# A change to a kernel

A Trainium2 kernel in raw Bass. Each change is traced through the code before it is run; then its result is given, and at the end why.

## The inputs

From the reference program:

~~~python
kernel_name = 'mk_decoder_preln_d2_seqx_r4_d5b6ad'
~~~

The reference program's inputs, by name, type and shape:

~~~text
x: float32 [4, 512, 256]
ctx_512: float32 [4, 1024, 128]
L0_attn_Wq: float32 [256, 256]
L0_attn_bq: float32 [256]
L0_attn_Wk: float32 [256, 256]
L0_attn_bk: float32 [256]
L0_attn_Wv: float32 [256, 256]
L0_attn_bv: float32 [256]
L0_xattn_Wk: float32 [256, 256]
L0_xattn_bk: float32 [256]
L0_xattn_Wq: float32 [256, 256]
L0_xattn_bq: float32 [256]
L0_xattn_Wv: float32 [256, 256]
L0_xattn_bv: float32 [256]
L0_xattn_Wck: float32 [128, 256]
L0_xattn_bck: float32 [256]
L0_xattn_Wcq: float32 [256, 256]
L0_xattn_bcq: float32 [256]
L0_xattn_Wcv: float32 [128, 256]
L0_xattn_bcv: float32 [256]
L0_xattn_Wp: float32 [256, 256]
L0_xattn_bp: float32 [256]
L0_ffn_weight: float32 [256, 256]
L0_ffn_bias: float32 [256]
L1_attn_W_qkv: float32 [256, 768]
L1_attn_b_qkv: float32 [768]
L1_attn_W_out: float32 [256, 256]
L1_attn_b_out: float32 [256]
L1_attn_w_sur: float32 [256]
L1_attn_b_sur: float32 []
L1_attn_threshold: float32 []
L1_xattn_ln1_g: float32 [256]
L1_xattn_ln1_b: float32 [256]
L1_xattn_ln2_g: float32 [256]
L1_xattn_ln2_b: float32 [256]
L1_xattn_a1_wq: float32 [16, 256, 32]
L1_xattn_a1_wk: float32 [16, 256, 32]
L1_xattn_a1_wv: float32 [16, 256, 32]
L1_xattn_a1_li1_w: float32 [512, 256]
L1_xattn_a1_li1_b: float32 [256]
L1_xattn_a1_lnx_g: float32 [256]
L1_xattn_a1_lnx_b: float32 [256]
L1_xattn_a1_lny_g: float32 [256]
L1_xattn_a1_lny_b: float32 [256]
L1_xattn_a1_ln3_g: float32 [256]
L1_xattn_a1_ln3_b: float32 [256]
L1_xattn_a1_li2_w: float32 [256, 1024]
L1_xattn_a1_li2_b: float32 [1024]
L1_xattn_a1_li3_w: float32 [1024, 256]
L1_xattn_a1_li3_b: float32 [256]
L1_xattn_a2_wq: float32 [16, 256, 32]
L1_xattn_a2_wk: float32 [16, 128, 32]
L1_xattn_a2_wv: float32 [16, 128, 32]
L1_xattn_a2_li1_w: float32 [512, 256]
L1_xattn_a2_li1_b: float32 [256]
L1_xattn_a2_lnx_g: float32 [256]
L1_xattn_a2_lnx_b: float32 [256]
L1_xattn_a2_lny_g: float32 [128]
L1_xattn_a2_lny_b: float32 [128]
L1_xattn_a2_ln3_g: float32 [256]
L1_xattn_a2_ln3_b: float32 [256]
L1_xattn_a2_li2_w: float32 [256, 1024]
L1_xattn_a2_li2_b: float32 [1024]
L1_xattn_a2_li3_w: float32 [1024, 256]
L1_xattn_a2_li3_b: float32 [256]
L1_ffn_Wg: float32 [256, 8]
L1_ffn_bg: float32 [8]
L1_ffn_W1: float32 [8, 256, 1024]
L1_ffn_b1: float32 [8, 1024]
L1_ffn_W2: float32 [8, 1024, 256]
L1_ffn_b2: float32 [8, 256]
~~~

## The kernel

This version passes the check below. Parts that the changes do not touch are left out, as marked.

~~~python
from contextlib import ExitStack, contextmanager
import concourse.bass as bass
from concourse import mybir
F32 = mybir.dt.float32
BF16 = mybir.dt.bfloat16
U32 = mybir.dt.uint32
ALU = mybir.AluOpType
ACT = mybir.ActivationFunctionType
AX = mybir.AxisListType
P = 128
B, T, C = 4, 512, 256
TC, CC = 1024, 128
QT, KT, CT = T // P, C // P, TC // P
H, J = 16, 4
HG, W = H // J, 32
D16 = C // H
BANK = 512
EPS = 1e-5
# ... lines 19 to 22 left out
GRID_MAX = 7.5
MAGIC = 12582912.0
def build(nc, dram, out):
    ctx = ExitStack()
    with ctx:
        ctx.enter_context(nc.allow_non_contiguous_dma(reason="bias vectors to columns, once"))
        psum = ctx.enter_context(nc.psum_tensor("psum", [P, 8, BANK], F32))
        x5 = nc.dram_tensor("x_after_layers", [B, P, QT, C], F32, kind="Internal").ap()
        ident = ctx.enter_context(nc.sbuf_tensor("ident", [P, P], F32))
        nhalf = ctx.enter_context(nc.sbuf_tensor("nhalf", [P, QT * QT], F32))
# ... lines 33 to 40 left out
def stage(nc, tag, *names):
    with ExitStack() as s:
        sems = [s.enter_context(nc.semaphore(f"{tag}_{n}")) for n in names]
        with nc.Block() as block:
            yield (block, *sems)
        nums = sorted(x.num for x in sems)
        while nums:
# ... lines 48 to 59 stand in the diff
    def on_vector(dve, then, i=0, src=src, row=None):
        if row is not None:
            row(0)
        for t in range(n):
            if row is not None and t + 1 < n:
                row(t + 1)
            if row is not None:
# ... lines 67 to 72 left out
        dve.tensor_scalar(eps_var[:, 0:n], mv[:, 0:n, 1], EPS, None, ALU.add).then_inc(var_ready, 1)
        dve.wait_ge(rstd_ready, i + 1)
    def on_pool(pool, i=0):
        pool.wait_ge(var_ready, i + 1)
        pool.tensor_tensor(rstd[:, 0:n], eps_var[:, 0:n], nhalf[:, 0:n], ALU.pow).then_inc(rstd_ready, 1)
    return on_vector, on_pool
def decoder_layers(nc, es, dram, x5, psum, ident, nhalf, b1c):
    def sb(name, shape, dt=F32):
        return es.enter_context(nc.sbuf_tensor(name, shape, dt))
# ... lines 82 to 91 left out
    wBp = sb("wBp", [P, HG, C])
    colB, colQK = sb("colB", [P, 2, HG]), sb("colQK", [P, 4, HG])
    wC = sb("wC", [P, KT, C])
# ... lines 95 to 102 left out
    R = {n: rows[:, i, :] for i, n in enumerate(
# ... lines 104 to 121 left out
    x, xa, xo = (sb(n, [P, QT, C]) for n in ("x", "xa", "xo"))
    x_pair, c_all = sb("x_pair", [P, 4, T]), sb("c_pair", [P, 2 * TC + 8])
    c_pair = c_all[:, 0:2 * TC].rearrange("p (a n) -> p a n", a=2)
    xh = x_pair[:, 0:2, :].rearrange("p a (b n) -> p (a b) n", n=C)
    xT = x_pair[:, 2:4, :]
    cT, cnT = c_pair[:, 0:1, :], c_pair[:, 1:2, :]
    yT = sb("yT", [P, HG, T])
    stack = sb("stack", [P, 16384], BF16)
    vbig_all, prob_all = sb("vbig", [P, CT * H * W + 8]), sb("prob", [P, 8 * T + 16])
    vbig = vbig_all[:, 0:CT * H * W]
# ... lines 132 to 136 left out
    stats, mv = sb("stats", [P, CT, 6]), sb("mv", [P, CT, 2])
    eps_var, rstd = sb("eps_var", [P, CT]), sb("rstd", [P, CT])
    small, inverse = sb("small", [P, 32]), sb("inverse", [P, QT * J])
    yT2 = yT[:, KT:2 * KT, :]
    work = stack[:, :].bitcast(F32)
    hT = work[:, 0:FT * T].rearrange("p (f n) -> p f n", f=FT)
    V = vbig[:, 0:QT * H * W].rearrange("p (k n) -> p k n", k=QT)
# ... lines 144 to 150 left out
    def load_qkv(eng, i):
# ... lines 152 to 156 left out
        for w, n in ((w1q, "wq"), (w1k, "wk"), (w1v, "wv")) if i == 1 else ((w2q, "wq"),):
            s = dram[f"L1_xattn_a{i}_{n}"].rearrange("h (k p) d -> k p h d", p=P)
            for k in range(w.shape[1]):
                eng.dma_start(w[:, k, :].rearrange("p (h d) -> p h d", d=W), s[k]).then_inc(slot_loaded[i], 16)
# ... lines 161 to 166 left out
    def load_context(eng, which):
        eng.dma_start(context[:, :, :], dram["ctx_512"][which].rearrange("o (t p) c -> p (o t) c", p=P)).then_inc(rows_in, 16)
    def load_x(eng, which):
        eng.dma_start(x[:, :, :], dram["x"][which].rearrange("o (t p) c -> p (o t) c", p=P)).then_inc(rows_in, 16)
    def load_rows(eng, which):
        load_x(eng, which)
# ... lines 173 to 201 stand in the diff
    vectors, expert_biases = yT[0:n_cols, 0, 0:P], yT[0:NE * FT, 1, 0:P]
    unpadded = [work[:, 1024 + i * KT * C:1024 + (i + 1) * KT * C].rearrange("p (k n) -> p k n", k=KT) for i in range(4)]
    n_late = [0]
    with stage(nc, "start", "blanked", "cleared", "shaped", "zeroed", "linear_in", "small_in", "small_turned", "columns",
               "raw_in", "bias_in", "dc", "quant", "turned") as (
            block, blanked, cleared, shaped, zeroed, linear_in, small_in, small_turned, columns,
            raw_in, bias_in, dc, quant, turned):
# ... lines 209 to 213 left out
        def _(sp):
            def late(dst, src):
                sp.dma_start(dst, src).then_inc(loads, 16)
                n_late[0] += 1
            sp.dma_start(xa[:, 0:KT, :], dram["L0_ffn_weight"].rearrange("(k p) n -> p k n", p=P)).then_inc(linear_in, 16)
# ... lines 219 to 287 left out
        def _(dve):
            then = chained(dve, dc)
            dve.memset(columns_in, 0.0).then_inc(blanked, 1)
            dve.memset(ident[:, :], 1.0).then_inc(cleared, 1)
            dve.memset(avg[:, :], float(H) / 128.0).then_inc(cleared, 1)
            dve.memset(prob[:, 2, 0, 0:P], FAR).then_inc(cleared, 1)
            dve.memset(prob[:, 2, 1, 0:P], -BIG).then_inc(cleared, 1)
            dve.memset(ones_f[:, :], 1.0)
            dve.memset(minus_one[:, :], -1.0)
# ... lines 297 to 305 stand in the diff
            dve.tensor_copy(identb[:, :], ident[:, :])
            dve.tensor_copy(hide_below[:, :], prob[:, 2, 0, 0:P])
            dve.tensor_copy(hide_above[:, :], prob[:, 2, 1, 0:P])
# ... lines 309 to 312 left out
            dve.tensor_tensor(colB[:, 0, :], colB[:, 0, :], colB[:, 1, :], ALU.add)
        @block.tensor
        def _(pe):
# ... lines 316 to 318 left out
            pe.transpose(psum[:, KT + 1, 0:NE * FT], expert_biases, ident[0:NE * FT, 0:NE * FT]).then_inc(small_turned, 1)
            pe.wait_ge(quant, 1)
# ... lines 321 to 324 left out
    def keep_running(pe, times, bank, at=3 * P):
        for _ in range(times):
            pe.matmul(psum[:, bank, at:at + P], ident[:, :], ident[:, :], start=True, stop=True, skip_group_check=True)
    def norm(tag, src, dst=None, turns=(), gain=None, n=QT, width=C, also=None, first=None, more=(), idle=(0, 0),
             beside=None):
        kts = width // P
        passes = [(src, dst, gain)] + list(more)
        jobs, before, loading = first or ((), None, None)
        names = ("dc", "var_ready", "rstd_ready", "normed", "turned", "raw_turned", "summed", "made",
                 "prepared", "pc", "beside_summed")
        with stage(nc, tag, *names) as (block, dc, var_ready, rstd_ready, normed, turned, raw_turned,
# ... lines 336 to 340 left out
                def _(sp):
                    loading(sp)
            @block.gpsimd
            def _(pool):
                if before is not None:
                    before(pool, chained(pool, pc))
                    pool.sem_inc(prepared, 1)
                for i in range(len(passes)):
                    on_pool(pool, i)
            @block.vector
            def _(dve):
# ... lines 352 to 361 left out
                for i, (src_, dst_, gain_) in enumerate(passes):
# ... lines 363 to 367 left out
                    for t in range(n):
                        ins = dve.tensor_scalar(dst_[:, t, :], src_[:, t, :], mv[:, t, 0:1], rstd[:, t:t + 1],
# ... lines 370 to 428 left out
    def products(tag, jobs, before=None, start_wait=None, storing=None):
# ... lines 430 to 454 left out
            def _(act):
                evacuate(act, "act")
            @block.vector
            def _(dve):
                if before is not None:
                    dve.wait_ge(prepared, 1)
                evacuate(dve, "dve")
            @block.gpsimd
            def _(pool):
                if before is not None:
                    before(pool, chained(pool, pc))
                    pool.sem_inc(prepared, 1)
            if storing is not None:
                @block.sync
                def _(sp):
                    for t in range(QT):
                        sp.wait_ge(dve_free, t + 1)
                        storing(sp, t).then_inc(stored, 16)
                    sp.wait_ge(stored, 16 * QT)
    ROWS = 96
    def into_rows(dst, resid, lhs, w, n=C):
        jobs = []
        for t in range(QT):
            pairs = [(lhs[:, k, t * P:(t + 1) * P], w[:, k, :]) for k in range(w.shape[1])]
            def f(eng, bank, t=t):
                return eng.tensor_tensor(dst[:, t, :], bank, resid[:, t, :], ALU.add)
            jobs.append(("dve", pairs, n, f))
        return jobs
    def add_rows(dst, *parts):
        def before(pool, then):
            for part in parts:
                for t in range(QT):
                    p_ = part[:, t, :] if len(part.shape) == 3 else part
                    ins = pool.tensor_tensor(dst[:, t, :], dst[:, t, :], p_, ALU.add)
                then(ins)
        return before
# ... lines 491 to 505 left out
    def whole_heads(tag, q, k, v, V, n_keys, QTg, KTg, MQ, MK, anti=False, wait=None, loading=None, terms=None):
        (wq, srcQ), (wk, srcK), wv = q, k, v
        kts, halves, scale = n_keys // P, n_keys // BANK, W ** -0.5
# ... lines 509 to 516 left out
        first = of_group(0)
# ... lines 518 to 524 left out
        BEHIND = 4
# ... lines 526 to 553 left out
        before = list(range(n_before))
# ... lines 555 to 577 left out
        with stage(nc, tag, "projected", "taken", "split_by_pool", "stored", "placed_a", "placed_b", "measured", "freed",
# ... lines 579 to 768 left out
            def _(dve):
# ... lines 770 to 805 left out
                for n, (g, kt) in enumerate(steps):
# ... lines 807 to 809 left out
                    if g and s < 4:
# ... lines 811 to 814 left out
                        then(dve.reciprocal(rs[:, part], rs[:, part]))
                        if s == 3:
                            dve.tensor_tensor(yT[:, g - 1, :], ob[:, :], rs[:, :], ALU.mult).then_inc(divided, 1)
                    if s == kts - 1 and g + 1 < HG:
                        dve.wait_ge(weighed, n + 1)
# ... lines 820 to 826 stand in the diff
        units = [(t, j, h) for t in range(QT) for j in range(J) for h in range(halves)]
        NU, nm = len(units), QT * J
        def of_group(g):
# ... lines 830 to 832 left out
        first, twos = of_group(0), kts // 2
        jobs = first + of_group(1) + of_tiles(0, twos // 2) + of_group(2) + of_group(3) + of_tiles(twos // 2, twos)
        if ready:
            first = [("q", 0, 0)]
# ... lines 837 to 839 left out
        BEHIND = 4
        quads = [(t, h) for t in range(QT) for h in range(halves)]
        events = [("quad", 0, u) for u in range(len(quads))]
        for g in range(1, HG):
            mine = [("one", g, u) for u in range(NU)]
            behind = BEHIND if g > 1 else 0
# ... lines 846 to 872 left out
        before = list(range(n_before))
# ... lines 874 to 898 left out
        with stage(nc, tag, "projected", "taken", "split_by_pool", "stored", "placed_a", "placed_b", "measured", "freed",
# ... lines 900 to 923 left out
            def _(pe):
# ... lines 925 to 945 left out
                def event(i):
# ... lines 947 to 956 left out
                    if kind == "quad":
# ... lines 958 to 964 left out
                        for j in range(J):
                            r = W * j
                            last = pe.matmul(psum[:, b0 + j, 0:n], QTg[r:r + W, g, t * P:(t + 1) * P],
                                             KTg[r:r + W, g, h * BANK:h * BANK + n], start=not causal, stop=True,
                                             skip_group_check=True)
# ... lines 970 to 977 left out
                    pe.matmul(ring(i)[:, 0:n], MQ[0:ROWS, g % 2, j, t * P:(t + 1) * P],
                              MK[0:ROWS, g % 2, j, h * BANK:h * BANK + n], start=not causal, stop=True,
                              skip_group_check=True).then_inc(measured, 1)
# ... lines 981 to 1023 left out
                pe.wait_ge(taken, len(jobs))
# ... lines 1025 to 1027 left out
                for n, (g, kt) in enumerate(steps):
                    if n + 1 < len(steps):
                        score(n + 1)
                    if kt == 1 and g:
# ... lines 1032 to 1045 stand in the diff
            def _(act):
                act.preload_act_table_set("natural_log_exp_and_others")
                def keys_to_high(g):
                    if g >= 3:
                        act.wait_ge(stored, 64 * (g - 2))
                    for h in range(halves):
                        act.copy(high("k", g, h), whole("k", g, h)).then_inc(keys_high, 1)
                for i, (kind, g, h) in enumerate(jobs):
                    act.wait_ge(projected, i + 1)
                    bank = bank_of(i)
                    if kind == "v":
# ... lines 1057 to 1059 left out
                        last.then_inc(taken, 1)
# ... lines 1061 to 1065 left out
                    if g == 0:
                        act.activation(whole(kind, g, h), bank, ACT.Identity, bias=bias).then_inc(taken, 1)
# ... lines 1068 to 1071 left out
                    act.activation(high(kind, g, h), bank, ACT.Identity, bias=bias).then_inc(taken, 1)
                    if ready and g == 1:
                        keys_to_high(1)
                for n, (g, kt) in enumerate(steps):
                    q0 = first_query(kt)
                    for p in range(2):
# ... lines 1078 to 1081 left out
                        act.activation(prob[:, i % 4, :, q0:T], psum[:, 2 * p:2 * p + 2, q0:T], ACT.Exp,
                                       scale=scale).then_inc(exped, 1)
            @block.gpsimd
            def _(pool):
                pool.memset(pad[:, :, :], 0.0).then_inc(pads_zero, 1)
                for kind, g, h in splits:
                    if ready and kind == "k":
                        pool.wait_ge(keys_high, (g - 1) * halves + h + 1)
                    else:
# ... lines 1091 to 1096 stand in the diff
                            i = 2 * n + p
                            pool.wait_ge(exped, i + 1)
                            d = prob[:, i % 4, :, kt * P:(kt + 1) * P]
                            pool.affine_select(d, d, [[0, 2], [1, P]], ALU.is_ge, 0.0, base=0,
                                               channel_multiplier=-1).then_inc(masked, 1)
            @block.vector
            def _(dve):
                then = chained(dve, dc)
                def event(i):
                    kind, g, u = events[i]
                    dve.wait_ge(measured, i + 1)
                    if kind == "turn":
                        dve.tensor_tensor(QTg[:, g, :], QTg[:, g, :], ring(i), ALU.add).then_inc(freed, 1)
                        return
                    if kind == "quad":
# ... lines 1112 to 1114 left out
                        dve.tensor_reduce(found[:, c:c + J], psum[:, b0:b0 + 4, 0:keys_of(t)], AX.X, ALU.max).then_inc(freed, 1)
# ... lines 1116 to 1130 left out
                dve.memset(V[:, :, :].rearrange("p t (h w) -> p (t h) w", w=W)[:, :, D16:W], 1.0).then_inc(pads_one, 1)
                for ev in before + early:
                    event(ev)
                for n, (g, kt) in enumerate(steps):
# ... lines 1135 to 1138 left out
                    if kt == 3 and g:
                        divide(dve, then, g - 1, spread_in, divided, 0, add)
                    for ev in during[n][1]:
                        event(ev)
                    if kt == kts - 1:
                        dve.wait_ge(weighed, n + 1)
# ... lines 1145 to 1150 stand in the diff
                             start=True, stop=True, skip_group_check=True)
        last.then_inc(gathered, 1)
    def invert(dve, g, gathered, inverted):
        dve.wait_ge(gathered, g + 1)
        dve.reciprocal(inverse[:, :], psum[:, 6 + g % 2, 0:QT * J]).then_inc(inverted, 1)
        dve.wait_ge(inverted, 2 * g + 1)
        dve.tensor_copy(rs.rearrange("p (m w) -> p m w", w=W),
                        inverse[:, :].unsqueeze(2).to_broadcast([P, QT * J, W])).then_inc(inverted, 1)
# ... lines 1159 to 1164 left out
    def divide(dve, then, g, spread_in, divided, g0=0, add=None):
        bank = psum[:, 6 + g % 2, :]
        dve.wait_ge(spread_in, g + 1)
        if add is None:
            dve.tensor_tensor(yT[:, g0 + g, :], ob[:, :], bank, ALU.mult).then_inc(divided, 1)
        else:
            then(dve.tensor_tensor(ob[:, :], ob[:, :], bank, ALU.mult))
            dve.scalar_tensor_tensor(yT[:, g0 + g, :], ob[:, :], add[:, g0 + g:g0 + g + 1],
                                     yT[:, g0 + g, :], ALU.add, ALU.add).then_inc(divided, 1)
        dve.wait_ge(divided, g + 1)
    e = Shared()
# ... lines 1176 to 1182 stand in the diff
        dram, hT, ident, into_rows, load_qkv
    e.mlp_loaded, e.nc, e.norm, e.ob, e.gather_sums, e.invert, e.spread_inverses, e.divide, e.identb = \
        mlp_loaded, nc, norm, ob, gather_sums, invert, spread_inverses, divide, identb
    e.mv, e.eps_var, e.rstd = mv, eps_var, rstd
# ... lines 1187 to 1190 left out
    e.parts2, e.prob, e.products, e.psum,  e.quantise, e.stats, e.hide_below = \
        parts2, prob, products, psum, quantise, stats, hide_below
    e.q_stack, e.rs, e.rscale, e.scal, e.scale, e.slot_loaded, e.sm, e.small = \
        q_stack, rs, rscale, scal, scale, slot_loaded, sm, small
    e.vbig, e.w1k, e.w1q, e.w1v, e.w2k = \
# ... lines 1196 to 1198 left out
    e.wBp, e.wBq, e.wBv, e.wC, e.wD, e.wDo, e.w_li1 = \
        wBp, wBq, wBv, wC, wD, wDo, w_li1
    e.w_li2, e.w_li3, e.w_sur, e.work, e.x, e.x5, e.xT = \
        w_li2, w_li3, w_sur, work, x, x5, xT
    e.xa, e.xh, e.xo, e.yT, e.yT2 = \
# ... lines 1204 to 1207 left out
    e.x_pair, e.c_all, e.vbig_all, e.prob_all, e.parts_all = x_pair, c_all, vbig_all, prob_all, parts_all
# ... lines 1209 to 1212 left out
        def _(sp):
            sp.wait_ge(slot_loaded[0], 48)
            sp.wait_ge(rows_in, 32)
def batch(e, b):
    nc, dram, psum, R, Ccol, ident = e.nc, e.dram, e.psum, e.R, e.Ccol, e.ident
    x, xh, xa, xo, xT, yT2, yT = e.x, e.xh, e.xa, e.xo, e.xT, e.yT2, e.yT
    one = bass.ds(b, 1)
    following = bass.ds((b + 1) & (B - 1), 1)
# ... lines 1221 to 1227 stand in the diff
    work, stack = e.work, e.stack
    e.whole_heads("e1", (e.w1q, xT), (e.w1k, yT2), e.w1v, e.V, T,
                  work[:, 0:2048].rearrange("p (g n) -> p g n", g=HG), work[:, 2048:4096].rearrange("p (g n) -> p g n", g=HG),
                  stack[:, 8192:12288].rearrange("p (s j n) -> p s j n", s=2, j=J),
                  stack[:, 12288:16384].rearrange("p (s j n) -> p s j n", s=2, j=J),
                  anti=True, wait=(e.slot_loaded[1], 96), loading=lambda sp: e.load_qkv(sp, 2))
    clear(nc, e.slot_loaded[1])
    mlp_unit(e, 1, xa, then_norms=((R["L1_xattn_ln2_g"], R["L1_xattn_ln2_b"]),
# ... lines 1236 to 1243 left out
    mlp_unit(e, 2, xa, storing=lambda sp, t: sp.dma_start(x5[:, t, :], xa[:, t, :]), following=following)
def clear(nc, sem):
    nc.all_engine_barrier(sems_to_clear=range(sem.num, sem.num + 1))
def load_mlp(e, eng, i):
    eng.dma_start(e.w_li2[:, :, :], e.dram[f"L1_xattn_a{i}_li2_w"].rearrange("(k p) n -> p k n", p=P)).then_inc(e.mlp_loaded, 16)
    eng.dma_start(e.w_li3[:, :, :], e.dram[f"L1_xattn_a{i}_li3_w"].rearrange("(k p) n -> p k n", p=P)).then_inc(e.mlp_loaded, 16)
def twice_normed(e, first, gain, turns):
    nc, psum, ident, x, xh, xa = e.nc, e.psum, e.ident, e.x, e.xh, e.xa
    stats, mv, eps_var, rstd = e.stats, e.mv, e.eps_var, e.rstd
    jobs, row, _none = first
    N = 2 * P
    HALVES = ((0, 1), (2, 3))
    with stage(nc, "Do", "prepared", "joined", "added", "dc", "var_ready", "rstd_ready", "normed", "turned") as (
# ... lines 1257 to 1273 left out
        def _(act):
            for h in range(2):
                act.wait_ge(turned, h + 1)
                for target, g, b_ in turns:
                    for k in range(KT):
                        act.activation(target[:, k, h * N:(h + 1) * N], psum[:, h, k * N:(k + 1) * N], ACT.Identity,
                                       bias=b_[:, k:k + 1], scale=g[:, k:k + 1])
        @block.gpsimd
        def _(pool):
            for t in range(QT):
                pool.tensor_tensor(x[:, t, :], x[:, t, :], row, ALU.add).then_inc(prepared, 1)
            for h in range(2):
                s = slice(2 * h, 2 * h + 2)
                for i in range(2):
                    pool.wait_ge(var_ready, 2 * h + i + 1)
                    pool.tensor_tensor(rstd[:, s], eps_var[:, s], e.nhalf[:, 0:2], ALU.pow).then_inc(rstd_ready, 1)
        @block.vector
        def _(dve):
            then = chained(dve, dc)
            def join(t):
                dve.wait_ge(joined, t + 1)
                dve.wait_ge(prepared, t + 1)
                jobs[t][1](dve, psum[:, 4 + t, 0:C]).then_inc(added, 1)
                dve.wait_ge(added, t + 1)
                return dve.bn_stats(stats[:, t, :], x[:, t, :])
            def variance(h, factor, shift):
                for t in HALVES[h]:
                    last = dve.bn_aggr(mv[:, t, :], stats[:, t, :])
                then(last)
                s = slice(2 * h, 2 * h + 2)
                dve.tensor_scalar(eps_var[:, s], mv[:, s, 1], factor, shift, ALU.mult, ALU.add).then_inc(var_ready, 1)
# ... lines 1305 to 1318 left out
            def normalise(h):
                dve.wait_ge(rstd_ready, 2 * h + 2)
                for t in HALVES[h]:
                    dve.tensor_scalar(xh[:, t, :], xa[:, t, :], mv[:, t, 0:1], rstd[:, t:t + 1],
                                      ALU.subtract, ALU.mult).then_inc(normed, 1)
# ... lines 1324 to 1333 left out
def mlp_unit(e, i, target, storing=None, then_norms=None, following=None):
    nc, psum, ident, R, Ccol = e.nc, e.psum, e.ident, e.R, e.Ccol
    a = f"L1_xattn_a{i}_"
    w_li1, xo, xa, xh, xT, hT, yT = e.w_li1[i - 1], e.xo, e.xa, e.xh, e.xT, e.hT, e.yT
    stats, mv, eps_var, rstd = e.stats, e.mv, e.eps_var, e.rstd
    ln3_g, ln3_b, li2_b = Ccol[a + "ln3_g"], Ccol[a + "ln3_b"], Ccol[a + "li2_b"]
    N = 2 * P
    HALVES = ((0, 1), (2, 3))
# ... lines 1342 to 1344 left out
    FALL = (2, 3, 4, 5)
    parts = [xa, R[a + "li3_b"]] + ([e.x] if i == 2 else [])
# ... lines 1347 to 1377 left out
            def join(t):
                for k in range(HG):
                    if k == HG - 1:
                        pe.wait_ge(yT_in, t + 1)
                    last = pe.matmul(psum[:, t, 0:C], yT[:, k, t * P:(t + 1) * P], w_li1[:, k, :],
                                     start=(k == 0), stop=(k == HG - 1))
                last.then_inc(joined, 1)
            def turn(h, round_, bank):
                pe.wait_ge(normed, QT * round_ + 2 * h + 2)
                for k in range(KT):
                    for t in HALVES[h]:
                        c = k * N + t % 2 * P
                        last = pe.transpose(psum[:, bank, c:c + P], xh[:, t, k * P:(k + 1) * P], ident[:, :])
                last.then_inc(turned, 1)
# ... lines 1392 to 1459 left out
            def inverse_root(n, h):
                pool.wait_ge(var_ready, n)
                s = slice(2 * h, 2 * h + 2)
                pool.tensor_tensor(rstd[:, s], eps_var[:, s], e.nhalf[:, 0:2], ALU.pow).then_inc(rstd_ready, 1)
# ... lines 1464 to 1487 left out
            def join(t):
                dve.wait_ge(joined, t + 1)
                dve.wait_ge(prepared, t + 1)
                dve.tensor_tensor(xo[:, t, :], psum[:, t, 0:C], xo[:, t, :], ALU.add).then_inc(added, 1)
                dve.wait_ge(added, t + 1)
                return dve.bn_stats(stats[:, t, :], xo[:, t, :])
            def variance(h):
                for t in HALVES[h]:
                    last = dve.bn_aggr(mv[:, t, :], stats[:, t, :])
                then(last)
                s = slice(2 * h, 2 * h + 2)
                dve.tensor_scalar(eps_var[:, s], mv[:, s, 1], EPS, None, ALU.add).then_inc(var_ready, 1)
            def normalise(n, h, src):
                dve.wait_ge(rstd_ready, n)
                for t in HALVES[h]:
                    dve.tensor_scalar(xh[:, t, :], src[:, t, :], mv[:, t, 0:1], rstd[:, t:t + 1],
                                      ALU.subtract, ALU.mult).then_inc(normed, 1)
# ... lines 1505 to 1544 left out
    nc, psum, ident, x, xh, xT = e.nc, e.psum, e.ident, e.x, e.xh, e.xT
    qkv = e.vbig[:, 0:QT * 3 * C].rearrange("p (t n) -> p t n", t=QT)
    context, cn, cT, cnT = e.context, e.normed_context, e.cT, e.cnT
    N = 2 * P
    HALVES = ((0, 1), (2, 3))
    stats = e.scr[:, 0:6 * QT].rearrange("p (t s) -> p t s", s=6)
    mv = e.scr[:, 32:32 + 2 * QT].rearrange("p (t s) -> p t s", s=2)
    eps_var, rstd = e.scr[:, 48:48 + QT], e.scr[:, 64:64 + QT]
    parts = [(t, n0, n) for t in range(QT) for n0, n in ((0, 2 * C), (2 * C, C))]
# ... lines 1554 to 1586 left out
        def _(act):
            act.wait_ge(raw_turned, 1)
            act.copy(cT.rearrange("p k (a n) -> p (k a) n", n=BANK), psum[:, 6:8, :]).then_inc(raw_in, 1)
            for h in range(2):
                act.wait_ge(turned, h + 1)
                act.copy(xT[:, :, h * N:(h + 1) * N], psum[:, h, :].rearrange("p (k n) -> p k n", k=KT)).then_inc(xT_in, 1)
            act.wait_ge(cn_turned, 1)
            act.activation(cnT.rearrange("p k (a n) -> p (k a) n", n=BANK), psum[:, 6:8, :], ACT.Identity,
                           bias=affine[1][:, 0:1], scale=affine[0][:, 0:1])
        @block.gpsimd
        def _(pool):
            for h in range(2):
                s = slice(2 * h, 2 * h + 2)
                pool.wait_ge(var_ready, h + 1)
                pool.tensor_tensor(rstd[:, s], eps_var[:, s], e.nhalf[:, 0:2], ALU.pow).then_inc(rstd_ready, 1)
            pool.wait_ge(var_ready, 3)
            pool.tensor_tensor(e.rstd[:, 0:CT], e.eps_var[:, 0:CT], e.nhalf[:, 0:CT], ALU.pow).then_inc(rstd_ready, 1)
# ... lines 1604 to 1615 left out
            def normalise(h):
                dve.wait_ge(rstd_ready, h + 1)
                for t in HALVES[h]:
                    dve.tensor_scalar(xh[:, t, :], x[:, t, :], mv[:, t, 0:1], rstd[:, t:t + 1],
                                      ALU.subtract, ALU.mult).then_inc(normed, 1)
# ... lines 1621 to 1647 left out
def landmark_attention(e):
    nc, psum, x, ident = e.nc, e.psum, e.x, e.ident
# ... lines 1650 to 1662 left out
    HALVES = ((0, 1), (2, 3))
# ... lines 1664 to 1669 left out
    with stage(nc, "Asm", "keyed", "keys_by_act", "keys_by_dve", "maxed", "exped", "dc", "soft", "turned", "copied", "lm", "lm_in", "k2",
# ... lines 1671 to 1675 left out
        def _(sp):
            sp.wait_ge(e.loads, 16 * e.n_late)
            e.load_kv(sp)
        @block.vector
        def _(dve):
# ... lines 1681 to 1696 left out
            for t in range(QT):
                ins = dve.tensor_tensor(k3[:, t, :], half(t, 1), half(t, 2), ALU.mult)
# ... lines 1699 to 1774 left out
def standard_attention(e):
    x, xT, V, Vc = e.x, e.xT, e.V, e.Vc
    work, stack, colQK, psum = e.work, e.stack, e.colQK, e.psum
    ready = 2
    def late_values(pe, summed):
        for a in range(ready):
            for i in range(2):
                last = pe.matmul(psum[:, 4 + a, i * C:(i + 1) * C], e.cT[:, 0, (CT - 2 * ready + 2 * a + i) * P:(CT - 2 * ready + 2 * a + i + 1) * P],
                                 e.wBcv[:, 0, :], start=True, stop=True)
            last.then_inc(summed, 1)
    def take_late_values(act, summed):
        for a in range(ready):
            act.wait_ge(summed, a + 1)
            for i in range(2):
# ... lines 1789 to 1794 stand in the diff
                   stack[:, 12288:16384].rearrange("p (s j n) -> p s j n", s=2, j=J), causal=True)
# ... lines 1796 to 1856 stand in the diff
    raw = e.prob[:, :, :, :].rearrange("p a b n -> p (a b n)")[:, 0:QT * 2 * C].rearrange("p (t n) -> p t n", t=QT)
    rawv = raw.rearrange("p t (i h d) -> p t i h d", i=2, d=D16)
    square = [xo[:, 2 * i:2 * i + 2, :].rearrange("p a n -> p (a n)") for i in range(2)] + \
        [e.cT[:, 0, i * 2 * C:(i + 1) * 2 * C] for i in range(2)]
    imp, spike = e.small[:, 0:4], e.small[:, 4:8]
    nmin, root, small_c, small_s, big_c, big_s = (e.vbig[:, VW + i * NV:VW + (i + 1) * NV] for i in range(6))
# ... lines 1863 to 1968 left out
        def _(sp):
            e.load_qkv(sp, 1)
# ... lines 1971 to 2181 left out
    jobs = []
    for t in range(QT):
        pairs = [(e.yT[:, g, t * P:(t + 1) * P], e.wDo[:, g, :]) for g in range(HG)]
        def f(eng, bank, t=t):
# ... lines 2186 to 2188 left out
NTL, TL = B * T * 2 // 256 + NE - 1, 256
def mixture(nc, es, dram, x5, out, psum, ident, nhalf, b1c):
    def sb(name, shape, dt=F32):
        return es.enter_context(nc.sbuf_tensor(name, shape, dt))
    NT = B * QT
# ... lines 2194 to 2214 left out
    count_u, counted = sb("count_u", [P, 24], U32), sb("counted", [P, 24])
# ... lines 2216 to 2219 left out
    stats, mv = sb("mstats", [P, NT, 6]), sb("mmv", [P, NT, 2])
    eps_var, rstd = sb("mev", [P, NT]), sb("mrstd", [P, NT])
# ... lines 2222 to 2236 left out
        def _(sp):
            for b in range(B):
                sp.dma_start(xs[:, b * QT:(b + 1) * QT, :], x5[b]).then_inc(batch_in[b], 16)
            sp.dma_start(wg[:, :, :], dram["L1_ffn_Wg"].rearrange("(k p) n -> p k n", p=P)).then_inc(in_, 16)
            sp.dma_start(bg[:, :], dram["L1_ffn_bg"].partition_broadcast(P)).then_inc(in_, 16)
            sp.dma_start(b2s[:, :], dram["L1_ffn_b2"]).then_inc(in_, 16)
            sp.wait_ge(in_, 16 * 3)
# ... lines 2244 to 2276 left out
            def normalise(b):
                dve.wait_ge(rstd_ready, b + 1)
                for t in range(b * QT, (b + 1) * QT):
                    dve.tensor_scalar(xn[0][:, t, 0:C], xs[:, t, :], mv[:, t, 0:1], rstd[:, t:t + 1],
                                      ALU.subtract, ALU.mult).then_inc(normed, 1)
# ... lines 2282 to 2398 left out
        def _(act):
            act.wait_ge(ready, 1)
            act.activation(ex[:, :, :], lg[:, :, :], ACT.Exp).then_inc(exped, 1)
            for i in range(4):
                act.wait_ge(turned, i + 1)
                act.copy(combT[:, i * T:(i + 1) * T], psum[0:NE, i, :]).then_inc(exped, 1)
# ... lines 2405 to 2423 left out
        def _(pool):
            pool.wait_ge(placed, 1)
            pool.wait_ge(cleared, n_cleared)
            for t in range(NT):
                for i in range(2):
                    pool.indirect_dma_start(out=x_sorted[:, :], out_offset=bass.IndirectOffsetOnAxis(
                        ap=pos[:, i, t:t + 1], axis=0), in_=xn[i][:, t, :], in_offset=None).then_inc(sent, 16)
# ... lines 2431 to 2470 left out
        def _(pool):
            for t in range(NTL):
                for a in range(halves):
                    pool.wait_ge(yready, halves * t + a + 1)
                    pool.indirect_dma_start(out=y_rows[:, :], out_offset=bass.IndirectOffsetOnAxis(
                        ap=xg[:, t % XS, a, C + 1:C + 2].bitcast(U32), axis=0), in_=yg[:, t % 2, a, :],
                        in_offset=None).then_inc(y_out[t % 2], 16)
# ... lines 2478 to 2558 left out
def kernel(**inputs):
# ... lines 2560 to 2564 left out
    for name, a in inputs.items():
# ... lines 2566 to 2569 left out
        dram[name] = nc.dram_tensor(f"in_{name}", a.shape, mybir.dt.from_np(a.dtype), kind="ExternalInput").ap()
# ... lines 2571 to 2574 left out
~~~

## The check

Each version is built for the chip and then run in the instruction-level simulator with its race detector on. The run must end, and the outputs must be finite and agree with the reference within bounds. A version can fail by a data race, a semaphore race, a deadlock, NaN or inf, wrong values, a read of memory that it has not written, or a refusal by the build. The simulator fills memory that was never written with NaN and refuses most reads of bytes that still belong to an earlier tile.

## Change 1, to the kernel above

~~~diff
--- before.py
+++ after.py
@@ -48,12 +48,13 @@
             n = next((i for i, v in enumerate(nums) if v != nums[0] + i), len(nums))
             nc.all_engine_barrier(sems_to_clear=range(nums[0], nums[0] + n))
             nums = nums[n:]
-def chained(eng, sem):
-    count = [0]
+def chained(eng, sem, behind=0, count=None):
+    count = [0] if count is None else count
     def then(ins):
         count[0] += 1
         ins.then_inc(sem, 1)
-        eng.wait_ge(sem, count[0])
+        if count[0] > behind:
+            eng.wait_ge(sem, count[0] - behind)
     return then
 def norm_stats(nc, tag, src, stats, mv, rstd, eps_var, nhalf, n, sems):
     chain, var_ready, rstd_ready = sems
@@ -173,29 +174,43 @@
         load_context(eng, which)
     def spread(v):
         return v.partition_broadcast(P)
-    def quantise(dve, then, src, n, a, b_, c_, amax, scale, rscale):
-        nb = n * C // 32
-        s3 = src.rearrange("p t (b e) -> p (t b) e", e=32)
-        a3 = a.rearrange("p t (b e) -> p (t b) e", e=32)
-        wide3 = [P, nb, 32]
-        then(dve.tensor_reduce(amax, s3, AX.X, ALU.max, apply_absolute_value=True))
-        then(dve.tensor_scalar(scale, amax, 1.0 / GRID_MAX, 1e-30, ALU.mult, ALU.max))
-        then(dve.reciprocal(rscale, scale))
-        then(dve.tensor_tensor(a3, s3, rscale.unsqueeze(2).to_broadcast(wide3), ALU.mult))
-        then(dve.tensor_tensor(b_, a, a, ALU.mult))
-        dve.tensor_scalar(c_, b_, 4.0, -4.0, ALU.is_ge, ALU.mult)
-        then(dve.tensor_scalar(src, b_, 16.0, -2.0, ALU.is_ge, ALU.mult))
-        then(dve.scalar_tensor_tensor(b_, c_, 8.0, src, ALU.add, ALU.add))
-        then(dve.tensor_scalar(c_, c_, -1.0 / 32.0, 0.125, ALU.mult, ALU.add))
-        then(dve.scalar_tensor_tensor(c_, src, -0.125, c_, ALU.mult, ALU.add))
-        then(dve.tensor_tensor(a, a, b_, ALU.mult))
-        then(dve.tensor_scalar(src, a, MAGIC, None, ALU.add))
-        then(dve.tensor_scalar(src, src, MAGIC, None, ALU.subtract))
-        then(dve.tensor_tensor(b_, src, a, ALU.subtract))
-        then(dve.tensor_scalar(b_, b_, 0.5, None, ALU.is_ge))
-        then(dve.tensor_tensor(src, src, b_, ALU.subtract))
-        then(dve.tensor_tensor(src, src, c_, ALU.mult))
-        then(dve.tensor_tensor(s3, s3, scale.unsqueeze(2).to_broadcast(wide3), ALU.mult))
+    def quantise(dve, then, parts, done):
+        def blocks(v):
+            return v.rearrange("p t (b e) -> p (t b) e", e=32)
+        def per_block(v, n):
+            return v.unsqueeze(2).to_broadcast([P, n * C // 32, 32])
+        for src, n, a, b_, c_, amax, scale, rscale in parts:
+            then(dve.tensor_reduce(amax, blocks(src), AX.X, ALU.max, apply_absolute_value=True))
+        for src, n, a, b_, c_, amax, scale, rscale in parts:
+            then(dve.tensor_scalar(scale, amax, 1.0 / GRID_MAX, 1e-30, ALU.mult, ALU.max))
+        for src, n, a, b_, c_, amax, scale, rscale in parts:
+            then(dve.reciprocal(rscale, scale))
+        for src, n, a, b_, c_, amax, scale, rscale in parts:
+            then(dve.tensor_tensor(blocks(a), blocks(src), per_block(rscale, n), ALU.mult))
+        for src, n, a, b_, c_, amax, scale, rscale in parts:
+            then(dve.tensor_tensor(b_, a, a, ALU.mult))
+        for src, n, a, b_, c_, amax, scale, rscale in parts:
+            then(dve.tensor_scalar(c_, b_, 4.0, -4.0, ALU.is_ge, ALU.mult))
+        for src, n, a, b_, c_, amax, scale, rscale in parts:
+            then(dve.tensor_scalar(src, b_, 16.0, -2.0, ALU.is_ge, ALU.mult))
+        for src, n, a, b_, c_, amax, scale, rscale in parts:
+            then(dve.scalar_tensor_tensor(b_, c_, 8.0, src, ALU.add, ALU.add))
+        for src, n, a, b_, c_, amax, scale, rscale in parts:
+            then(dve.tensor_scalar(c_, c_, 1.0 / 32.0, -0.125, ALU.mult, ALU.add))
+        for src, n, a, b_, c_, amax, scale, rscale in parts:
+            then(dve.scalar_tensor_tensor(c_, src, 0.125, c_, ALU.mult, ALU.add))
+        for src, n, a, b_, c_, amax, scale, rscale in parts:
+            then(dve.tensor_tensor(a, a, b_, ALU.mult))
+        for src, n, a, b_, c_, amax, scale, rscale in parts:
+            then(dve.tensor_scalar(src, a, MAGIC, None, ALU.add))
+        for src, n, a, b_, c_, amax, scale, rscale in parts:
+            then(dve.scalar_tensor_tensor(b_, src, MAGIC, a, ALU.subtract, ALU.subtract))
+        for src, n, a, b_, c_, amax, scale, rscale in parts:
+            then(dve.scalar_tensor_tensor(src, b_, 0.5, src, ALU.is_ge, ALU.subtract))
+        for src, n, a, b_, c_, amax, scale, rscale in parts:
+            then(dve.scalar_tensor_tensor(src, src, MAGIC, c_, ALU.add, ALU.mult))
+        for src, n, a, b_, c_, amax, scale, rscale in parts:
+            dve.tensor_tensor(blocks(src), blocks(src), per_block(scale, n), ALU.mult).then_inc(done, 1)
     amax, scale, rscale = (ob[:, i * 32:(i + 1) * 32] for i in range(3))
     n_rows = n_cols + 6 * HG
     columns_in = yT[0:n_rows, 0, 0:P]
@@ -297,9 +312,9 @@
             dve.memset(ones_b[:, :], 1.0)
             dve.memset(nhalf[:, :], -0.5)
             dve.wait_ge(linear_in, 16)
-            quantise(dve, then, xa[:, 0:KT, :], KT, xo[:, 0:KT, :], xh[:, 0:KT, :],
-                     work[:, 0:KT * C].rearrange("p (t n) -> p t n", t=KT), amax[:, 0:16], scale[:, 0:16], rscale[:, 0:16])
-            dve.sem_inc(quant, 1)
+            quantise(dve, then, [(xa[:, 0:KT, :], KT, xo[:, 0:KT, :], xh[:, 0:KT, :],
+                                  work[:, 0:KT * C].rearrange("p (t n) -> p t n", t=KT),
+                                  amax[:, 0:16], scale[:, 0:16], rscale[:, 0:16])], quant)
             dve.wait_ge(shaped, 5)
             strips = ident[:, :].rearrange("p (j w) -> p j w", w=W)
             dve.tensor_copy(pads_of[:, :], strips[:, :, D16])
@@ -820,7 +835,8 @@
                         if g:
                             dve.wait_ge(divided, g)
                         dve.tensor_copy(ob[:, :], psum[:, 6, :]).then_inc(values_lifted, 1)
-    def narrow_heads(tag, q, k, v, V, n_keys, QTg, KTg, MQ, MK, causal=False, add=None, ready=0):
+    def narrow_heads(tag, q, k, v, V, n_keys, QTg, KTg, MQ, MK, causal=False, add=None, ready=0,
+                     next_products=(), beside=None):
         (wq, bq, srcQ), (wk, bk, srcK), wv = q, k, v
         kts, halves, scale = n_keys // P, n_keys // BANK, D16 ** -0.5
         steps = [(g, kt) for g in range(HG) for kt in range(kts)]
@@ -1032,14 +1048,25 @@
                         gather(g - 1)
                     for ev in during[n][0]:
                         event(ev)
+                    if g == HG - 1 and kt >= 4:
+                        if kt == 4 and next_products:
+                            pe.wait_ge(divided, HG - 1)
+                        for t, k in next_products[2 * kt - 8:2 * kt - 6]:
+                            join_attention(pe, t, k)
                     weigh(n)
                     if kt == 2 and g:
                         spread_inverses(pe, g - 1, inverted, spread_in)
                     for ev in during[n][1]:
                         event(ev)
-                keep_running(pe, 3, 3)
+                for t, k in next_products[8:10]:
+                    join_attention(pe, t, k)
+                if not next_products:
+                    keep_running(pe, 3, 3)
                 gather(HG - 1)
-                keep_running(pe, 2, 3)
+                for t, k in next_products[10:]:
+                    join_attention(pe, t, k)
+                if not next_products:
+                    keep_running(pe, 2, 3)
                 spread_inverses(pe, HG - 1, inverted, spread_in)
                 keep_running(pe, 6, 3)
             @block.scalar
@@ -1091,6 +1118,8 @@
                         pool.wait_ge(taken, jobs.index((kind, g, h)) + 1)
                     pool.tensor_tensor(middle(kind, g, h), whole(kind, g, h), high(kind, g, h),
                                        ALU.subtract).then_inc(split_by_pool, 1)
+                if beside is not None:
+                    beside(pool)
                 if causal:
                     for n, (g, kt) in enumerate(steps):
                         for p in range(2):
@@ -1145,6 +1174,9 @@
                         dve.tensor_copy(ob[:, :], psum[:, 6 + g % 2, :]).then_inc(lifted, 1)
                 invert(dve, HG - 1, gathered, inverted)
                 divide(dve, then, HG - 1, spread_in, divided, 0, add)
+    def join_attention(pe, t, k):
+        return pe.matmul(psum[:, 4 + t // 2, t % 2 * C:(t % 2 + 1) * C], yT[:, k, t * P:(t + 1) * P], wBp[:, k, :],
+                         start=(t % 2 == 0 and k == 0), stop=(k == HG - 1), skip_group_check=True)
     def gather_sums(pe, g, gathered):
         for t in range(QT):
             last = pe.matmul(psum[:, 6 + g % 2, t * J:(t + 1) * J], ob[:, t * P:(t + 1) * P], pads_of[:, :],
@@ -1176,7 +1208,7 @@
     e.Ccol, e.R, e.ROWS, e.V, e.Vc, e.add_rows, e.amax = \
         Ccol, R, ROWS, V, Vc, add_rows, amax
     e.whole_heads, e.stack, e.colQK, e.nhalf, e.minus_one = whole_heads, stack, colQK, nhalf, minus_one
-    e.keep_running = keep_running
+    e.keep_running, e.join_attention = keep_running, join_attention
     e.narrow_heads, e.avg, e.bA, e.bD, e.cT, e.cnT, e.colB = \
         narrow_heads, avg, bA, bD, cT, cnT, colB
     e.dram, e.hT, e.ident, e.into_rows, e.load_qkv = \
@@ -1221,7 +1253,9 @@
     a2 = "L1_xattn_a2_"
     beginning(e, (Ccol[a2 + "lny_g"], Ccol[a2 + "lny_b"]))
     landmark_attention(e)
-    last_products = hyperbolic_attention(e, fp6_linear(e, standard_attention(e)))
+    standard_attention(e)
+    fp6_linear(e)
+    last_products = hyperbolic_attention(e)
     a1 = "L1_xattn_a1_"
     twice_normed(e, last_products, (R["L1_xattn_ln1_g"], R["L1_xattn_ln1_b"]),
                  [(xT, Ccol[a1 + "lnx_g"], Ccol[a1 + "lnx_b"]), (yT2, Ccol[a1 + "lny_g"], Ccol[a1 + "lny_b"])])
@@ -1789,6 +1823,9 @@
                 act.copy(Vc[:, CT - 2 * ready + 2 * a + i, :].rearrange("p (h w) -> p h w", w=W)[:, :, 0:D16],
                          psum[:, 4 + a, i * C:(i + 1) * C].rearrange("p (h w) -> p h w", w=D16))
     e.norm("n2", x, e.xh, turns=[(xT, None, None)], idle=(8, 5), beside=(late_values, take_late_values))
+    def add_bias(pool):
+        for t in range(QT):
+            pool.tensor_tensor(x[:, t, :], x[:, t, :], e.R["L0_xattn_bp"], ALU.add)
     e.narrow_heads("Ba", (e.wBq, colQK[:, 0, :], xT), (e.wBk, colQK[:, 1, :], xT), e.wBv, V, T,
                    work[:, 0:2048].rearrange("p (g n) -> p g n", g=HG), work[:, 2048:4096].rearrange("p (g n) -> p g n", g=HG),
                    stack[:, 8192:12288].rearrange("p (s j n) -> p s j n", s=2, j=J),
@@ -1796,61 +1833,147 @@
     e.narrow_heads("Bca", (e.wBcq, colQK[:, 2, :], xT), (e.wBck, colQK[:, 3, :], e.cT), e.wBcv, Vc, TC,
                    work[:, 0:2048].rearrange("p (g n) -> p g n", g=HG), e.context_keys,
                    stack[:, 12288:16384].rearrange("p (s j n) -> p s j n", s=2, j=J),
-                   stack[:, 4096:12288].rearrange("p (s j n) -> p s j n", s=2, j=J), add=e.colB[:, 0, :], ready=ready)
-    return e.into_rows(x, x, e.yT, e.wBp), e.add_rows(x, e.R["L0_xattn_bp"]), lambda sp: load_mlp(e, sp, 1)
-def fp6_linear(e, first):
-    nc, psum, x, xh = e.nc, e.psum, e.x, e.xh
-    e.norm("Bo", x, xh, first=first)
-    sc = [e.vbig[:, i * QT * C:(i + 1) * QT * C].rearrange("p (t n) -> p t n", t=QT) for i in range(3)]
+                   stack[:, 4096:12288].rearrange("p (s j n) -> p s j n", s=2, j=J), add=e.colB[:, 0, :], ready=ready,
+                   next_products=[(t, k) for t in range(QT) for k in range(HG - 1)], beside=add_bias)
+def fp6_linear(e):
+    nc, psum, x, xh, xT, ident, R = e.nc, e.psum, e.x, e.xh, e.xT, e.ident, e.R
+    stats, mv, eps_var, rstd = e.stats, e.mv, e.eps_var, e.rstd
+    N = 2 * P
+    HALVES = ((0, 1), (2, 3))
+    scratch = [e.vbig[:, i * QT * C:(i + 1) * QT * C].rearrange("p (t n) -> p t n", t=QT) for i in range(3)]
     keys = e.work[:, 4096:8192].rearrange("p (g n) -> p g n", g=HG)
     values = e.work[:, 0:4096].rearrange("p (t n) -> p t n", t=CT)
     jobs = [("k", g, h) for g in range(HG) for h in range(2)] + [("v", t, 0) for t in range(CT)]
-    with stage(nc, "Cq", "dc", "quant", "turned", "projected", "taken") as (
-            block, dc, quant, turned, projected, taken):
+    nb = N // 16
+    def tiles(v, h):
+        return v[:, 2 * h:2 * h + 2, :]
+    def blocks(v, h):
+        return v[:, h * nb:(h + 1) * nb]
+    def of_half(h):
+        return psum[:, 4 + h, :].rearrange("p (t n) -> p t n", t=2)
+    with stage(nc, "Cq", "joined", "added", "var_ready", "rstd_ready", "dc", "normed", "biased", "quant", "turned", "xT_in", "summed",
+               "projected", "taken", "x_turned") as (
+            block, joined, added, var_ready, rstd_ready, dc, normed, biased, quant, turned, xT_in, summed,
+            projected, taken, x_turned):
         @block.sync
         def _(sp):
+            load_mlp(e, sp, 1)
             sp.wait_ge(taken, 2 * HG)
             sp.dma_start(e.a2_keys, e.work[:, 4096:8192]).then_inc(e.a2_stored, 16)
             sp.wait_ge(taken, len(jobs))
             sp.dma_start(e.a2_values, e.work[:, 0:4096]).then_inc(e.a2_stored, 16)
-        @block.vector
-        def _(dve):
-            then = chained(dve, dc)
-            e.quantise(dve, then, xh[:, :, :], QT, *sc, e.amax, e.scale, e.rscale)
-            dve.sem_inc(quant, 1)
         @block.tensor
         def _(pe):
+            def turn(h, bank):
+                for k in range(KT):
+                    for t in HALVES[h]:
+                        c = k * N + t % 2 * P
+                        last = pe.transpose(psum[:, bank, c:c + P], xh[:, t, k * P:(k + 1) * P], ident[:, :])
+                return last
+            for h in range(2):
+                for t in HALVES[h]:
+                    last = e.join_attention(pe, t, HG - 1)
+                last.then_inc(joined, 1)
             pe.wait_ge(e.kv_loaded, 32)
             for i, (kind, g, h) in enumerate(jobs):
                 if i >= 4:
                     pe.wait_ge(taken, i - 3)
-                bank = psum[:, 2 + i % 4, :]
+                bank = psum[:, i % 4, :]
                 if kind == "k":
                     last = pe.matmul(bank, e.w2k[:, 0, g * P:(g + 1) * P], e.cnT[:, 0, h * BANK:(h + 1) * BANK],
                                      start=True, stop=True)
                 else:
                     last = pe.matmul(bank, e.cnT[:, 0, g * P:(g + 1) * P], e.w2v[:, 0, :], start=True, stop=True)
                 last.then_inc(projected, 1)
-            pe.wait_ge(quant, 1)
-            for t in range(QT):
-                for k in range(KT):
-                    last = pe.transpose(psum[:, k, t * P:(t + 1) * P], xh[:, t, k * P:(k + 1) * P], e.ident[:, :])
-            last.then_inc(turned, 1)
+            pe.wait_ge(taken, len(jobs))
+            e.keep_running(pe, 20, 0)
+            for h in range(2):
+                pe.wait_ge(quant, h + 1)
+                turn(h, 6 + h).then_inc(turned, 1)
+            for h in range(2):
+                pe.wait_ge(xT_in, h + 1)
+                pe.wait_ge(added, h + 1)
+                for t in HALVES[h]:
+                    for k in range(KT):
+                        last = pe.matmul(of_half(h)[:, t % 2, :], xT[:, k, t * P:(t + 1) * P], e.wC[:, k, :],
+                                         start=(t % 2 == 0 and k == 0), stop=(k == KT - 1), skip_group_check=True)
+                last.then_inc(summed, 1)
+            for h in range(2):
+                e.keep_running(pe, (10, 4)[h], 0)
+                pe.wait_ge(normed, 2 * QT - 2 + 2 * h)
+                turn(h, 6 + h).then_inc(x_turned, 1)
+            e.keep_running(pe, 6, 0)
         @block.scalar
         def _(act):
             for i, (kind, g, h) in enumerate(jobs):
                 act.wait_ge(projected, i + 1)
-                bank = psum[:, 2 + i % 4, :]
+                bank = psum[:, i % 4, :]
                 if kind == "v":
                     act.copy(values[:, g, :], bank).then_inc(taken, 1)
                     continue
                 act.copy(keys[:, g, h * BANK:(h + 1) * BANK], bank).then_inc(taken, 1)
-            act.wait_ge(turned, 1)
-            act.copy(e.xT[:, :, :], psum[:, 0:KT, :])
-    return e.into_rows(x, x, e.xT, e.wC), e.add_rows(x, e.R["L0_ffn_bias"]), None
-def hyperbolic_attention(e, first):
+            for h in range(2):
+                act.wait_ge(turned, h + 1)
+                act.copy(xT[:, :, h * N:(h + 1) * N], psum[:, 6 + h, :].rearrange("p (k n) -> p k n", k=KT)).then_inc(xT_in, 1)
+            for h in range(2):
+                act.wait_ge(x_turned, h + 1)
+                act.copy(xT[:, :, h * N:(h + 1) * N], psum[:, 6 + h, :].rearrange("p (k n) -> p k n", k=KT))
+        @block.gpsimd
+        def _(pool):
+            def inverse_root(n, h):
+                pool.wait_ge(var_ready, n)
+                s = slice(2 * h, 2 * h + 2)
+                pool.tensor_tensor(rstd[:, s], eps_var[:, s], e.nhalf[:, 0:2], ALU.pow).then_inc(rstd_ready, 1)
+            inverse_root(1, 0)
+            inverse_root(2, 1)
+            for h in range(2):
+                pool.wait_ge(normed, 2 * h + 2)
+                for t in HALVES[h]:
+                    ins = pool.tensor_tensor(x[:, t, :], x[:, t, :], R["L0_ffn_bias"], ALU.add)
+                ins.then_inc(biased, 1)
+            inverse_root(3, 0)
+            inverse_root(4, 1)
+        @block.vector
+        def _(dve):
+            counted = [0]
+            then = chained(dve, dc, 0, counted)
+            then_other_half = chained(dve, dc, 1, counted)
+            def join(h):
+                dve.tensor_tensor(tiles(x, h), of_half(h), tiles(x, h), ALU.add).then_inc(added, 1)
+            def variance(h, n):
+                dve.wait_ge(added, n)
+                for t in HALVES[h]:
+                    last = dve.bn_stats(stats[:, t, :], x[:, t, :])
+                then(last)
+                for t in HALVES[h]:
+                    last = dve.bn_aggr(mv[:, t, :], stats[:, t, :])
+                then(last)
+                s = slice(2 * h, 2 * h + 2)
+                dve.tensor_scalar(eps_var[:, s], mv[:, s, 1], EPS, None, ALU.add).then_inc(var_ready, 1)
+            def normalise(h, n):
+                dve.wait_ge(rstd_ready, n)
+                for t in HALVES[h]:
+                    dve.tensor_scalar(xh[:, t, :], x[:, t, :], mv[:, t, 0:1], rstd[:, t:t + 1],
+                                      ALU.subtract, ALU.mult).then_inc(normed, 1)
+            for h in range(2):
+                dve.wait_ge(joined, h + 1)
+                join(h)
+            for h in range(2):
+                variance(h, h + 1)
+            for h in range(2):
+                normalise(h, h + 1)
+            dve.wait_ge(normed, QT)
+            e.quantise(dve, then_other_half, [(tiles(xh, h), 2) + tuple(tiles(v, h) for v in scratch) +
+                                                      tuple(blocks(v, h) for v in (e.amax, e.scale, e.rscale)) for h in range(2)], quant)
+            for h in range(2):
+                dve.wait_ge(summed, h + 1)
+                dve.wait_ge(biased, h + 1)
+                join(h)
+                variance(h, h + 3)
+            for h in range(2):
+                normalise(h, h + 3)
+def hyperbolic_attention(e):
     nc, psum, x, V, ident, xo, xT = e.nc, e.psum, e.x, e.V, e.ident, e.xo, e.xT
-    e.norm("Co", x, e.xh, first=first, turns=[(xT, None, None)], idle=(11, 5))
     VW, NV = QT * H * W, QT * 2 * H
     QS, KS = (e.work[:, i * 2048:(i + 1) * 2048].rearrange("p (g n) -> p g n", g=HG) for i in range(2))
     wide = [e.work[:, i * 2048:(i + 1) * 2048].rearrange("p (t h w) -> p t h w", t=QT, h=H) for i in (2, 3)]
~~~

### Trace

1. The diff, hunk by hunk.
- `chained` gains `behind` and a shared `count`. It now waits for `count[0] - behind`.
- `quantise` takes a list of parts, interleaves them operation by operation, flips the sign of `c_`, and puts `done` on its last operation.
- The "start" stage calls it with one part and `quant`.
- `narrow_heads` gains `next_products` (PE, banks 4 and 5) and `beside` (Pool, `x`).
- `join_attention` is new: `yT`, `wBp`, banks 4 and 5.
- `batch` and `standard_attention` drop the "Bo" norm and add `add_bias`.
- `fp6_linear` is one stage "Cq" with 14 semaphores. It uses banks 0-3 (projections), 4 and 5 (sums), 6 and 7 (transposes).
- `hyperbolic_attention` drops its norm.

2. Arithmetic of `quantise`. The old `c_` was 0.125 + 0.125[b>=4] + 0.25[b>=16]. The new one is `c_/32 - 0.125` plus `0.125*src`, which is exactly its negative. `src = a + MAGIC` holds MAGIC + r. `b_ = (src - MAGIC) - a` is r - a. `(b_ >= 0.5) - src` is ind - r - MAGIC, an exact integer at that size. Adding MAGIC and multiplying by -c gives (r - ind)c, as before. Values agree.

3. The products inside "Bca". `next_products` has 4*3 = 12 entries. The slices are 0:2, 2:4, 4:6 and 6:8 at kt = 4..7, then 8:10 and 10:12. Each entry is issued once. Is `yT[:, 0..2]` written by then? `pe.wait_ge(divided, HG - 1)` is divided >= 3, and `divide` increments it on the write of `yT` for groups 0, 1, 2. Group 2 is divided at kt == 3 of group 3, so PE at kt == 4 asks for something DVE reaches. That division also follows the g = 3 events that precede it in DVE order; the ring definition and the event schedule are left out.

4. Flags in banks 4 and 5. `start` is set only for t even and k = 0, which clears the whole bank's bits. t odd, k = 0 then finds clear bits and overwrites, as the Trainium skill's PSUM page allows for disjoint columns of one bank. k = 3 comes in "Cq" after the stage's barrier, with bits still set, so it adds. Exps read banks 0-3 and group sums use 6 and 7, so the printed accesses stay apart.

5. `add_bias` on Pool: four adds to disjoint tiles of `x`, SBUF only. The printed "Bca" code does not read `x`, and the barrier precedes the join that does. Closed.

6. "Cq", first half of the work. PE issues t = 0, 1 at k = 3 (joined 1) and t = 2, 3 (joined 2). DVE reads bank 4 while PE may write bank 5: different banks. `added` becomes 1 and 2, and `variance(h, h + 1)` waits for them. Inside it, `then(last)` follows the stats and again the aggregates. `rstd_ready` 1 and 2 gate the normalising, and `normed` reaches 4. `dve.wait_ge(normed, QT)` then makes `xh` visible to `quantise`.

7. `quantise` with two halves and `behind=1`. Let the shared count be c0 before it. Operation 0 half 0 raises the count to c0+1 and waits for c0. Half 1 raises it to c0+2 and waits for c0+1. So operation 1 half 0 starts with operation 0 half 0 complete. After it the count is c0+3 and the wait is c0+2, so operation 1 half 1 starts with operation 0 half 1 complete. For each middle operation the pattern holds: the wait that protects half 1 is the one issued after half 0 of the same operation.

8. The last operations. There are 15 that go through `then`, so the 15th is `scalar_tensor_tensor(src, src, MAGIC, c_, ALU.add, ALU.mult)`. Its half 0 is count c0+29 and its half 1 is c0+30. After half 1 the wait is for c0+29. Next comes `dve.tensor_tensor(blocks(src), blocks(src), per_block(scale, n), ALU.mult).then_inc(done, 1)`, which does not go through `then`. Half 0 reads `xh` tiles 0-1, written at c0+29: ordered. Half 1 follows at once and reads and rewrites `xh` tiles 2-3, written at c0+30. Does any wait for c0+30 stand before it? Step 7 showed that wait came from half 0's own `then`, and here half 0 only does `.then_inc(done, 1)`. No wait on `dc` or `quant` lies between.

9. Could issue order on DVE close that? The Trainium skill's vector-engine page says the drain between operations does not make a same-engine read-after-write safe. It lists a semaphore as a remedy, and reports that one intervening operation removed the stale read on the chip. One operation does intervene here, so silicon may return the right value. It is still not a semaphore order, and the chaining of every earlier step pays for waits over exactly this distance. The write by the 15th operation and the access by the last remain unordered for half 1.

10. The "start" call has one part and `behind=0`, so the wait after the 15th operation covers it. No gap there.

11. Rest of "Cq". PE takes quant 1 and 2 and transposes to banks 6 and 7. ACT fills `xT`. The wC products wait for `xT_in` and `added`, so banks 4 and 5 have been read. Pool's bias add waits for `normed` 2 and 4, after DVE read `x`. The second joins wait for `summed` and `biased`. `added` reaches 3 and 4, matching `variance(h, h + 3)`. `var_ready` 3 and 4 match Pool's calls, and `normed` 6 and 8 match `2 * QT - 2 + 2 * h`. ACT's second write of `xT` follows `x_turned`, behind the wC matmuls in PE order. No cycle appears.

12. Weighing. Shapes, values, banks and semaphore totals trace through. The one hole is the last scaling of half 1 in `quantise`: its input's increment is never waited for on DVE, on every schedule. It would be met in the first "Cq" as a data race on `xh[:, 2:4, :]`. The remaining doubt is whether the detector counts the intervening instruction as an order.

Verdict before the run: it fails with a data race (chance of passing: 24 in 100).

### Result

The version failed with a data race.

~~~text
RaceCondition: Single-core race (core 0)
READ(x_pair) without proper synchronization with prior op WRITE(x_pair) which is DVE instruction #386, but this READ is only synchronized with DVE instructions through #385.
Prior Instruction I-3150 : DVE TensorScalarPtr wait:S[Cq_dc]>=32 out=[dt.float32@x_pair_set+512:[[2048, 128], [1, 512]]] in=[dt.float32@x_pair_set+512:[[2048, 128], [1, 512]], 12582912, dt.float32@vbig_set+2560:[[4104, 128], [1, 512]]] op0=AluOpType.add reverse0=False op1=AluOpType.mult reverse1=False apply_transpose=False is_tensor_scalar_addr=False is_scalar_tensor_tensor=True is_tensor_tensor_scan=False negate_second_output=False  update:S[Cq_dc]++1
Current Instruction I-3153 : DVE TensorTensor out=[dt.float32@x_pair_set+512:[[2048, 128], [1, 512]]] in=[dt.float32@x_pair_set+512:[[2048, 128], [1, 512]], dt.float32@ob_set+48:[[512, 128], [1, 16], [0, 32]]] op=AluOpType.mult  update:S[Cq_quant]++1
~~~

## Trying a fix

Step 8 found it. I-3150, DVE #386, is half 1's fifteenth operation, raising `Cq_dc` to 34 (4 + 30); I-3153 is half 1's last scaling, covered only through #385, count 33. A wait for 34 between the two scalings keeps the interleaving.

~~~diff
--- before.py
+++ after.py
@@ -56,4 +56,5 @@
         if count[0] > behind:
             eng.wait_ge(sem, count[0] - behind)
+    then.settle = lambda: eng.wait_ge(sem, count[0])
     return then
 def norm_stats(nc, tag, src, stats, mv, rstd, eps_var, nhalf, n, sems):
@@ -212,4 +213,5 @@
         for src, n, a, b_, c_, amax, scale, rscale in parts:
             dve.tensor_tensor(blocks(src), blocks(src), per_block(scale, n), ALU.mult).then_inc(done, 1)
+            then.settle()
     amax, scale, rscale = (ob[:, i * 32:(i + 1) * 32] for i in range(3))
     n_rows = n_cols + 6 * HG
~~~

After half 0's scaling, `settle` waits for 34, so half 1's read follows its producer. The repeat after half 1, and the call in "start", ask for counts already reached or certain to arrive, so no deadlock is added. The main risk is a second fault the first one hid, in the later half of "Cq" or in left-out users of banks 4 and 5; the printed waits there look complete. Chance of passing: 77 in 100.

The patched version passed the check.

The run confirms that the missing wait was the only fault the check met; the patched version was not run on a chip. The patch cures the fault: half 1's last scaling now follows its input by a semaphore wait, and every other lag of one stays. It gives up only the freedom to start that scaling before the input is complete. The `settle` calls after half 1 and in "start" add nothing needed, and the printed code shows no other place to mend.

## Why change 1 failed

The rule behind the message: the checker wants a wait or an explicit drain even between two DVE instructions when the later one reads what the earlier one wrote. In the `quantise` of the kernel before the change, every operation but one went through `then` with no lag, and that one, which writes `c_` from `b_`, was covered by the `then` of the operation right after it.

On a chip (not run) the outcome is unclear. The vector-engine page says the drain does not make a same-engine read-after-write safe, yet lists one intervening DVE operation among the things that removed the stale read, and the half-0 multiply intervenes here.

The trace in hindsight. The forecast was right, and steps 7 and 8 decided it; `wait:S[Cq_dc]>=32` in the message fits the lag they counted. One detail of step 1 is false: the "Bo" norm stood in `fp6_linear`, not in `batch` or `standard_attention`, and `add_bias` is added in `standard_attention` alone. Step 12 says too much with "never waited for on DVE": the first `then` of the later `variance(0, 3)` waits for 35 and so covers 34, but only after the scaling. Step 3's remark that DVE reaches group 2's division rested in part on a left-out event schedule; the patched version ran to its end. The doubt in steps 9 and 12 whether an intervening instruction counts as an order is settled for the checker: it does not. It stays open for the chip.

To carry over. When a chain of waits is loosened to lag by one, check the operations that follow outside the chain: where one depends on the newest link, a wait that covers that link's increment, or an explicit drain, must stand before it, because the lagging `then` does not supply it.
